# A change to a kernel

A Trainium2 kernel in raw Bass. Each change is traced through the code before it is run; then its result is given, and at the end why.

## The inputs

From the reference program:

~~~python
kernel_name = 'mk_macaron_d1_jaxref_r8_9aa959'
~~~

The reference program's inputs, by name, type and shape:

~~~text
L0_attn_x: float32 [8, 512, 128]
L0_attn_w_q: float32 [128, 128]
L0_attn_w_k: float32 [128, 32]
L0_attn_w_v: float32 [128, 32]
L0_attn_w_o: float32 [128, 128]
L0_ffn_ln1_w: float32 [128]
L0_ffn_ln1_b: float32 [128]
L0_ffn_w_qkv: float32 [128, 384]
L0_ffn_w_proj: float32 [128, 128]
L0_ffn_ln2_w: float32 [128]
L0_ffn_ln2_b: float32 [128]
L0_ffn_gate_w: float32 [128, 8]
L0_ffn_gate_b: float32 [8]
L0_ffn_w1: float32 [8, 128, 512]
L0_ffn_w2: float32 [8, 512, 128]
~~~

## The kernel

This version passes the check below. Parts that the changes do not touch are left out, as marked.

~~~python
from collections import namedtuple
from contextlib import ExitStack
import numpy as np
import concourse.bass as bass
from concourse import mybir
F32 = mybir.dt.float32
F32R = mybir.dt.float32r
U32 = mybir.dt.uint32
ALU = mybir.AluOpType
ACT = mybir.ActivationFunctionType
AX = mybir.AxisListType
P = 128
B, S, D = 8, 512, 128
H, HD = 16, 8
QT = S // P
NT = B * QT
G, J = 4, 4
NG = B * G
KV = 4
E, HID = 8, 512
HT = HID // P
V1 = HD + 1
NBLK = NT + E
# ... lines 24 to 40 left out
REGION = NT * P + P
def wait(eng, sem, value):
    if isinstance(value, int) and value <= 0:
        return
    eng.wait_ge(sem, value)
# ... lines 46 to 48 left out
def cols(tile, start, n):
    return tile[:, bass.ds(start, n)]
# ... lines 51 to 65 left out
def inverse_root(eng, link, c, value, out):
    half, odd = c.root[:, 0:QT], c.root[:, QT:2 * QT]
    link(eng.tensor_scalar(half, value, EPS, None, ALU.add))
    link(eng.tensor_tensor(out, half, c.minus_half[:, :], ALU.pow))
    link(eng.tensor_tensor(odd, out, out, ALU.mult))
    link(eng.tensor_tensor(odd, odd, half, ALU.mult))
    link(eng.tensor_scalar(odd, odd, -0.5, 1.5, ALU.mult, ALU.add))
    link(eng.tensor_tensor(out, out, odd, ALU.mult))
def chain(eng, sem):
    count = [0]
    def link(ins):
        count[0] += 1
        ins.then_inc(sem, 1)
        eng.wait_ge(sem, count[0])
# ... lines 80 to 84 left out
def load_x(sp, c, a, b):
    sp.dma_start(by_token(cols(c.X, b * S, S)), a["x"][b].rearrange("(t p) d -> p t d", p=P)).then_inc(c.x_loaded[b], 16)
def setup(nc, c, a):
    with ExitStack() as ctx:
# ... lines 89 to 104 left out
        def _(pool):
            nc.gpsimd.memset(c.ident[:, :], 0.0)
            nc.gpsimd.memset(c.upper[:, :], 1.0)
            nc.gpsimd.memset(c.minus_half[:, :], -0.5)
            nc.gpsimd.memset(c.ones[:, :], 1.0)
            nc.gpsimd.memset(c.before[:, 0:E], 0.0)
# ... lines 111 to 113 left out
            nc.gpsimd.iota(c.rows[:, :, D].bitcast(U32), pattern=[[P, NT]], base=0, channel_multiplier=1)
            nc.gpsimd.iota(c.empty[:, :, D].bitcast(U32), pattern=[[P, 2 * E]], base=NT * P, channel_multiplier=1)
            nc.gpsimd.affine_select(out=c.ident[:, :], in_=c.ident[:, :], compare_op=ALU.not_equal, fill=1.0,
                                    base=0, pattern=[[-1, P]], channel_multiplier=1)
            nc.gpsimd.affine_select(out=c.upper[:, :], in_=c.upper[:, :], compare_op=ALU.is_gt, fill=0.0,
                                    base=0, pattern=[[1, P]], channel_multiplier=-1)
            nc.gpsimd.iota(c.blocks_i[:, :], pattern=[[1, NBLK]], base=0, channel_multiplier=0)
            nc.gpsimd.iota(c.thresh_i[:, :], pattern=[[P, NT]], base=0, channel_multiplier=0)
# ... lines 122 to 128 left out
        def _(dve):
# ... lines 130 to 134 left out
            nc.vector.tensor_copy(c.down[:, :], c.down_i[:, :])
            nc.vector.tensor_copy(c.first[:, :], c.first_i[:, :])
# ... lines 137 to 144 left out
def later_loads(c, a):
    loads = [(c.w1[:, e * HID:(e + 1) * HID], a["w1"][e]) for e in range(E)]
    loads += [(cols(c.w2, e * HID, HID).rearrange("p (k n) -> p k n", k=HT), a["w2"][e].rearrange("(k p) n -> p k n", p=P))
# ... lines 148 to 158 left out
Turn = namedtuple("Turn", "first end engine done")
CONSUMER = {"max": "dve", "rows": "dve", "out": "dve", "gate": "dve", "z": "act", "q": "act", "qs": "act", "k": "act",
            "ks": "act", "v": "act", "a": "act", "proj": "act", "n": "act", "rank": "act"}
BETWEEN = (((-4, 0),), ((-4, 2), (-3, 0), (-3, 2)), ((-2, 0),), ((-2, 2),))
class Plan:
    def __init__(self, kinds):
        self.kinds = kinds
        self.last = G * len(kinds)
# ... lines 167 to 176 left out
        for n in range(self.last):
            for kt in range(QT):
                if n + AHEAD < self.last:
                    self.put([("max", n + AHEAD, kt, j) for j in range(J)])
                self.group(n, kt)
        for n in range(self.last, self.last + 8):
            self.both(n)
    def ffn(self, b):
        return self.kinds[b]
    def has(self, b):
        return 0 <= b < len(self.kinds)
    def attended(self, n):
        f = len(self.kinds) - 1
        if n == self.last + 1:
            return f
        return (n - 7) // G if n % G == 3 and 0 <= (n - 7) // G < f else None
    def renormed(self, n):
        f = len(self.kinds) - 2
        if n == self.last + 2:
            return f
        g = (n - 9) // G
        return g if n % G == 1 and self.has(g) and g != f and self.ffn(g) else None
    def ranked(self, n):
# ... lines 200 to 209 stand in the diff
            return f
        g = (n - 8) // G
        return g if n % G == 0 and 0 <= g < f and self.ffn(g) else None
    def put(self, names):
        for i, name in enumerate(names):
            width = 1 + (i == len(names) - 1 and len(names) % 2)
            engine = CONSUMER[name[0]]
            first = len(self.release)
            self.done[engine] += width
            self.turns[name] = Turn(first, first + width, engine, self.done[engine])
            self.release += [(engine, self.done[engine])] * width
# ... lines 221 to 223 left out
    def slot(self, n, kt):
        names = []
        r = n % G
        if kt == 0 and self.ranked(n) is not None:
            names += [("rank", self.ranked(n))]
        if self.attended(n) is not None:
            names += [("a" if kt == 0 else "proj", self.attended(n))]
        if self.renormed(n) is not None:
            names += [("n" if kt == 0 else "gate", self.renormed(n))]
        if r == 0 and self.has((n + 8) // G):
            names += [("z" if kt == 0 else "q", (n + 8) // G)]
        if r == 1 and self.has((n + 7) // G) and not self.ffn((n + 7) // G):
            names += [("qs" if kt == 0 else "k", (n + 7) // G)]
        if r == 2 and self.has((n + 6) // G):
            b = (n + 6) // G
            names += [("v" if kt else "k" if self.ffn(b) else "ks", b)]
        return names
    def group(self, n, kt):
        names = []
        if kt == 0 and 1 <= n + 1 < self.last:
            names += [("rows", n + 1)]
        if kt == 2 and 1 <= n <= self.last:
            names += [("out", n - 1)]
        if kt in (0, 2):
            names += self.slot(n, kt)
        self.groups[n, kt] = names
        self.put(names)
    def both(self, n):
        self.group(n, 0)
        self.group(n, 2)
def stream(nc, c, a, label, kinds):
    plan = Plan(kinds)
    turns, last = plan.turns, plan.last
    nb = len(kinds)
    first_ffn = kinds.index(True)
    gathers = label > 0
# ... lines 260 to 266 stand in the diff
        prob = c.work[:, :].rearrange("p (r j n) -> p r j n", r=4, j=J)
        q4, k4 = (v[:, :].rearrange("p (s a n) -> p s a n", s=SLOTS, a=PAIRS) for v in (c.Q, c.K))
        v4 = c.V[:, :].rearrange("p (b k g j e) -> p b k g j e", b=VSLOTS, k=QT, g=G, j=J)
        full, hi, lo = ([v[:, i * S:(i + 1) * S] for i in range(2)] for v in (c.full, c.hi, c.lo))
        def outputs(f):
            return c.rows[:, f % B * QT:(f % B + 1) * QT, 0:D]
        def tokens(tile, b):
            return cols(tile, b % B * S, S)
        def parts(j):
            r = TILE * (j % 2)
            return slice(r, r + TILE)
        def mcol(n, j, qt):
# ... lines 279 to 281 left out
        def released(eng, *name):
            t = turns[name]
            eng.wait_ge(s.freed if t.engine == "dve" else s.evacuated, t.done)
        def stored(eng, i, b):
# ... lines 286 to 288 left out
            wait(eng, s.stored[i], size * (b - 1))
        def store(eng, i, b, done, parts):
            at = b % B * G
            for part in parts:
                for copy in range(2 - i):
                    r = HD * ((2 - i) * part + copy)
                    eng.dma_start((c.q_scratch, c.k_scratch)[i][at:at + G, :, r:r + HD, :].rearrange("g t d n -> (g t) (d n)"),
# ... lines 296 to 303 left out
        def combine_batch(eng, link, done, b):
            n, y, x = outputs(b), by_token(tokens(c.Y, b)), by_token(tokens(c.X, b))
            link(eng.tensor_tensor(n, n, y, ALU.add))
            link(eng.tensor_scalar(n, n, 0.5, None, ALU.mult))
            done(eng.tensor_tensor(x, x, n, ALU.add))
        def norm_batch(eng, link, b, root):
            r, both = c.rstd[:, 0:QT], c.rstd[:, QT:2 * QT]
            mean, var = c.moments[:, 0, :, 0], c.moments[:, 0, :, 1]
            x, y, n = by_token(tokens(c.X, b)), by_token(tokens(c.Y, b)), by_token(c.normed[:, :])
            root(var, r)
            link(eng.tensor_tensor(n, x, each(mean), ALU.subtract))
            if plan.ffn(b):
                link(eng.tensor_tensor(y, n, each(r), ALU.mult))
                link(eng.tensor_tensor(both, r, r, ALU.mult))
                link(eng.tensor_tensor(both, both, var, ALU.mult))
                root(both, r)
                eng.tensor_tensor(n, y, each(r), ALU.mult).then_inc(s.normed, 1)
            else:
                eng.tensor_tensor(n, n, each(r), ALU.mult).then_inc(s.normed, 1)
        def te(x):
            return x.rearrange("p (t e) -> p t e", e=E)
        def inner(x, n):
            return x.rearrange("p (a o) -> p a o", o=1).broadcast_to((P, x.shape[1], n))
        def outer(x, n):
            return x.rearrange("p (o a) -> p o a", o=1).broadcast_to((P, n, x.shape[1]))
        def sum_experts(eng, link, out, x, temp):
            four, two = (temp[:, a:b].rearrange("p (t e) -> p t e", t=QT) for a, b in ((76, 92), (92, 100)))
            link(eng.tensor_tensor(four, te(x)[:, :, 0:4], te(x)[:, :, 4:8], ALU.add))
            link(eng.tensor_tensor(two, four[:, :, 0:2], four[:, :, 2:4], ALU.add))
            link(eng.tensor_tensor(out, two[:, :, 0], two[:, :, 1], ALU.add))
        def prior(t):
            return cols(c.before, t * E, E)
        def count(eng, link, f):
            i = f - first_ffn
            eng.wait_ge(s.onehot, i + 1)
            wait(eng, s.chosen, i)
            onehot = cols(c.onehot, i % 2 * QT * E, QT * E)
            for t in range(QT):
                ins = eng.tensor_tensor(prior(QT * i + t + 1), prior(QT * i + t), onehot[:, t * E:(t + 1) * E], ALU.add)
                if t < QT - 1:
                    link(ins)
            ins.then_inc(s.chosen, 1)
# ... lines 346 to 355 stand in the diff
        def rotate_batch(eng, link, i):
            link(eng.tensor_tensor(full[i], full[i], c.cos[:, :], ALU.mult))
            link(eng.tensor_tensor(c.swap[:, :], c.swap[:, :], c.sin[:, :], ALU.mult))
            eng.tensor_tensor(full[i], full[i], c.swap[:, :], ALU.add).then_inc(s.roped, 1)
        def whole_ready(eng, i, b):
            if plan.ffn(b):
                released(eng, "k" if i else "q", b)
            else:
                eng.wait_ge(s.hi, 2 * b + i + 1)
        def write_tails(eng, half):
            eng.wait_ge(s.tabled, 1)
            for expert in range(half, E, 2):
                row = eng.value_load(c.tail_at[0:1, expert:expert + 1], min_val=0, max_val=E * REGION - P)
                eng.dma_start(c.sorted_x[bass.ds(row, P), :], c.empty[:, expert, :]).then_inc(s.tails, 16)
        @block.sync
        def _(sp):
            def load(n):
# ... lines 373 to 375 left out
                if n == 1 or n % G == 0:
                    stored(sp, 0, n // G + 1)
# ... lines 378 to 380 left out
                if n == 1 or n % G == 0:
                    stored(sp, 1, n // G + 1)
# ... lines 383 to 387 left out
            def rows_of_max(n):
                g = n % SLOTS
                if n:
                    released(sp, "rows", n)
                else:
                    sp.wait_ge(s.first, 2)
# ... lines 394 to 398 left out
            if gathers:
                for b in range(EARLY + 1):
                    load_outputs(sp, c, b, s.gathered[b])
# ... lines 402 to 422 left out
            for n in range(last):
                if n + 1 < last:
                    rows_of_max(n + 1)
                if n + 4 < last:
# ... lines 427 to 432 left out
            for g in range(SLOTS):
                sp.wait_ge(s.max_rows[g], 32 * len(range(g, last, SLOTS)))
# ... lines 435 to 437 left out
            sp.wait_ge(s.tails, 16 * E)
        @block.gpsimd
        def _(pool):
            link = chain(pool, s.links)
            r = c.rstd[:, 0:QT]
            def combine_outputs(b):
                pool.wait_ge(s.gathered[b], 16)
# ... lines 445 to 451 left out
            def norm_again(f):
                i = f - first_ffn
# ... lines 454 to 458 left out
                nc.gpsimd.tensor_tensor(n, n, each(r), ALU.mult).then_inc(s.renormed, 1)
                pool.wait_ge(s.renormed, i + 1)
            def scatter(f):
                i = f - first_ffn
                pool.wait_ge(s.located, i + 1)
                for t in range(QT * i, QT * (i + 1)):
                    nc.gpsimd.indirect_dma_start(
                        c.sorted_x[:, :], bass.IndirectOffsetOnAxis(ap=c.pos[:, t:t + 1], axis=0),
                        c.rows[:, t, :], None).then_inc(s.scattered, 16)
            def rotate(i, b):
                released(pool, "ks" if i else "qs", b)
                rotate_batch(nc.gpsimd, link, i)
            def low_part(i, b):
                whole_ready(pool, i, b)
                stored(pool, i, b)
                nc.gpsimd.tensor_tensor(lo[i].bitcast(F32R), full[i], hi[i], ALU.subtract).then_inc(s.lo[i], 1)
                pool.wait_ge(s.lo[i], b + 1)
                store(pool, i, b, s.stored[i], (0, 1))
            def add(f):
                released(pool, "proj", f)
                res = tokens(c.Y if plan.ffn(f) else c.X, f)
                nc.gpsimd.tensor_tensor(res, res, c.added[:, :], ALU.add).then_inc(s.added, 1)
                pool.wait_ge(s.added, f + 1)
            if label == 0:
                nc.gpsimd.memset(c.K[:, :].bitcast(F32), -1.0).then_inc(c.k_clear, 1)
                nc.gpsimd.memset(c.V[:, :], 1.0).then_inc(c.v_clear, 1)
            if gathers:
                combine_outputs(EARLY)
            for n in range(-4, last + 8):
                k = n % G
                if plan.normed_again(n) is not None:
# ... lines 490 to 506 stand in the diff
                    b = (n + 7) // G
                    if b and plan.has(b) and plan.ffn(b):
                        low_part(0, b)
                    elif b and plan.has(b):
                        rotate(0, b)
                    if gathers and EARLY < (n + 11) // G < B:
                        combine_outputs((n + 11) // G)
                if k == 2:
                    b = (n + 6) // G
                    if b and plan.has(b) and plan.ffn(b):
                        low_part(1, b)
# ... lines 518 to 524 stand in the diff
                    if (n + 9) // G > EARLY and plan.has((n + 9) // G):
                        norm((n + 9) // G)
                if plan.attended(n) is not None:
                    add(plan.attended(n))
            pool.wait_ge(s.scattered, 16 * NT)
        @block.tensor
        def _(pe):
            def bank_for(*name):
                t = turns[name]
                for u in range(t.first, t.end):
                    if u >= RING:
                        engine, done = plan.release[u - RING]
                        pe.wait_ge(s.freed if engine == "dve" else s.evacuated, done)
                return ring[t.first % RING]
            def fill(ins, *name):
                t = turns[name]
                ins.then_inc(s.filled, t.end - t.first)
            def max_score(n, qt, j):
                bank = bank_for("max", n, qt, j)
                fill(nc.tensor.matmul(bank, q4[parts(j), n % SLOTS, j // 2, qt * P:(qt + 1) * P],
                                      k4[parts(j), n % SLOTS, j // 2, :], start=True, stop=True), "max", n, qt, j)
            def turn_max(n):
                pe.wait_ge(s.split, n + 1)
                bank = bank_for("rows", n) if n else outp
# ... lines 549 to 551 left out
                else:
                    ins.then_inc(s.first, 1)
            def score(n, kt, j):
                x = (n * QT + kt) * J + (j ^ 1)
                wait(pe, s.probs, x - EXPS + 1)
                nc.tensor.matmul(scp[x % EXPS][:, :], k4[parts(j), n % SLOTS, j // 2, kt * P:(kt + 1) * P],
                                 q4[parts(j), n % SLOTS, j // 2, :], start=True, stop=True).then_inc(s.scores, 1)
            def weigh(n, kt, half):
                if half == 0:
                    pe.wait_ge(s.probs, (n * QT + kt + 1) * J)
                    if kt == 0:
                        wait(pe, s.out_copied, n)
                    if kt == 0 and n % G == 0:
                        released(pe, "v", n // G)
# ... lines 566 to 571 left out
            def turn_out(n):
                bank = bank_for("out", n)
# ... lines 574 to 577 left out
            def turn_normed(b):
                bank = bank_for("z", b)
# ... lines 580 to 583 left out
            def project(kind, b):
                if kind in ("q", "k"):
                    w = c.wqk if plan.ffn(b) else c.wqk_mid
# ... lines 587 to 589 left out
                bank = bank_for(kind, b)
                released(pe, "z", b)
                fill(nc.tensor.matmul(bank, w[:, i * D:(i + 1) * D], c.zT[:, :], start=True, stop=True), kind, b)
            def project_v(b):
                wv, nv = (c.wv_ffn, D) if plan.ffn(b) else (c.wv, KV * HD)
                bank = bank_for("v", b)
                released(pe, "z", b)
# ... lines 597 to 600 left out
            def turn_attended(f):
                bank = bank_for("a", f)
                released(pe, "out", G * f + G - 1)
# ... lines 604 to 607 left out
            def project_out(f):
                bank = bank_for("proj", f)
                released(pe, "a", f)
                if label == 0 and f == 0:
                    pe.wait_ge(c.late, 16 * c.late_loads)
                weight = c.wproj if plan.ffn(f) else c.wo
                for t in range(QT):
                    ins = nc.tensor.matmul(bank[:, t * P:(t + 1) * P], c.turned[:, t * P:(t + 1) * P], weight[:, :],
                                           start=True, stop=True)
                fill(ins, "proj", f)
            def turn_renormed(f):
                bank = bank_for("n", f)
                pe.wait_ge(s.renormed, f - first_ffn + 1)
                n = outputs(f)
                for t in range(QT):
                    ins = nc.tensor.transpose(bank[:, t * P:(t + 1) * P], n[:, t, :], c.ident[:, :])
                fill(ins, "n", f)
            def gate(f):
                bank = bank_for("gate", f)
                released(pe, "n", f)
# ... lines 628 to 641 stand in the diff
            def group(n, kt):
                for kind, i in plan.groups.get((n, kt), ()):
                    if kind == "rows":
                        turn_max(i)
                    elif kind == "rank":
                        rank(i)
                    elif kind == "out":
                        turn_out(i)
                    elif kind == "z":
                        turn_normed(i)
                    elif kind == "v":
                        project_v(i)
                    elif kind == "a":
                        turn_attended(i)
                    elif kind == "proj":
                        project_out(i)
                    elif kind == "n":
                        turn_renormed(i)
                    elif kind == "gate":
                        gate(i)
# ... lines 662 to 669 left out
            def step(n, kt):
                m = n + AHEAD
                if kt == 0:
                    pe.wait_ge(s.max_rows[n % SLOTS], 32 * (n // SLOTS + 1))
                    if m < last:
                        loaded(m)
                for half in range(2):
                    for i, j in enumerate((2 * half + 1, 2 * half)):
                        if half == 1:
                            score(n, kt, j)
                        if m < last:
# ... lines 681 to 685 left out
                    elif n:
# ... lines 687 to 702 left out
            for n in range(last):
                for kt in range(QT):
                    step(n, kt)
            for half in range(2):
                weigh(last - 1, QT - 1, half)
            for n in range(last, last + 8):
# ... lines 709 to 711 left out
        def _(act):
            def evacuated(ins, *name):
                t = turns[name]
                ins.then_inc(s.evacuated, t.end - t.first)
            def copy_out(n):
# ... lines 717 to 719 left out
                nc.scalar.activation(c.outT[:, :], outp[:, :], ACT.Copy).then_inc(s.out_copied, 1)
            def copy_z(b, bank):
                if b:
                    filled(act, "v", b - 1)
                if plan.ffn(b):
                    ins = nc.scalar.activation(c.zT[:, :], bank, ACT.Identity, bias=c.ln[:, 1:2], scale=c.ln[:, 0:1])
                else:
                    ins = nc.scalar.activation(c.zT[:, :], bank, ACT.Copy)
                evacuated(ins, "z", b)
            def copy_qk(kind, b, bank):
                i = int(kind[0] == "k")
                if len(kind) > 1:
                    wait(act, s.roped, 2 * b + i)
                    evacuated(nc.scalar.activation(c.swap[:, :], bank, ACT.Copy), kind, b)
                    return
                stored(act, i, b)
                ins = nc.scalar.activation(full[i], bank, ACT.Copy)
                if plan.ffn(b):
                    ins = nc.scalar.activation(hi[i].bitcast(F32R), bank, ACT.Copy)
                evacuated(ins, kind, b)
            def high_part(i, b):
                act.wait_ge(s.roped, 2 * b + i + 1)
                nc.scalar.activation(hi[i].bitcast(F32R), full[i], ACT.Copy).then_inc(s.hi, 1)
            def copy_v(b, bank):
                if label == 0 and b == 0:
                    act.wait_ge(c.v_clear, 1)
                v = cols(c.V, b % VSLOTS * VCOLS, VCOLS)
                if plan.ffn(b):
                    ins = nc.scalar.activation(v.rearrange("p (h e) -> p h e", e=V1)[:, :, 0:HD],
                                               bank.rearrange("p (h d) -> p h d", d=HD), ACT.Copy)
                else:
                    h = QT * G
                    ins = nc.scalar.activation(v.rearrange("p (h j e) -> p h j e", h=h, j=J)[:, :, :, 0:HD],
                                               bank[:, 0:h * HD].rearrange("p (h j d) -> p h j d", h=h, j=1)
                                               .broadcast_to((P, h, J, HD)), ACT.Copy)
                evacuated(ins, "v", b)
            def copy_attended(f, bank):
                if f == nb - 1:
                    filled(act, "gate", f - 2)
                elif f:
                    filled(act, "gate" if plan.ffn(f - 1) else "proj", f - 1)
                evacuated(nc.scalar.activation(c.turned[:, :], bank, ACT.Copy), "a", f)
            def copy_added(f, bank):
# ... lines 763 to 771 stand in the diff
                elif f == nb - 1:
                    filled(act, "gate", nb - 2)
                evacuated(nc.scalar.activation(c.turned[:, :], bank, ACT.Identity, bias=c.ln[:, 3:4],
                                               scale=c.ln[:, 2:3]), "n", f)
            def group(n, kt):
                if kt == 0 and n % G == 2 and plan.has((n + 6) // G) and not plan.ffn((n + 6) // G):
                    high_part(0, (n + 6) // G)
                if kt == 0 and n % G == 3 and plan.has((n + 5) // G) and not plan.ffn((n + 5) // G):
                    high_part(1, (n + 5) // G)
                for kind, i in plan.groups.get((n, kt), ()):
                    if CONSUMER[kind] != "act":
                        continue
                    filled(act, kind, i)
                    bank = ring[turns[kind, i].first % RING]
                    if kind == "z":
                        copy_z(i, bank)
                    elif kind == "v":
                        copy_v(i, bank)
                    elif kind == "a":
                        copy_attended(i, bank)
                    elif kind == "proj":
                        copy_added(i, bank)
                    elif kind == "n":
                        copy_renormed(i, bank)
                    elif kind == "rank":
# ... lines 797 to 808 left out
            def roots(b):
                for i in range(1 + plan.ffn(b)):
                    act.wait_ge(s.var_ready, sum(1 + plan.ffn(x) for x in range(b)) + i + 1)
# ... lines 812 to 827 left out
            for n in range(last):
                for kt in range(QT):
                    wait(act, s.pv, QT * n + kt - 3)
# ... lines 831 to 838 left out
            copy_out(last - 1)
            for n in range(last, last + 8):
# ... lines 841 to 844 left out
        def _(dve):
            def freed(ins, *name):
                t = turns[name]
                ins.then_inc(s.freed, t.end - t.first)
            def take_max(n, qt, half):
                j = 2 * half
                u = turns["max", n, qt, j].first
                filled(dve, "max", n, qt, j + 1)
                at = mcol(n, j, qt)
                k = u % RING
                nc.vector.tensor_reduce(c.maxima[:, at:at + 9:8],
                                        c.banks[:, k * S:(k + 2) * S].rearrange("p (m n) -> p m n", m=2),
                                        AX.X, ALU.max).then_inc(s.freed, 2)
            def split_max(n):
                released(dve, "max", n, QT - 1, J - 1)
                whole = cols(c.maxima, 16 * (n % 2), 16).rearrange("p (t m) -> p t m", t=2)
                parts = cols(c.split, 32 * (n % 2), 32).rearrange("p (t i m) -> p t i m", t=2, i=2)
# ... lines 862 to 865 left out
            def copy_rows(n):
                if n >= 2:
                    dve.wait_ge(s.max_rows[(n - 2) % SLOTS], 32 * ((n - 2) // SLOTS + 1))
                if n:
                    bank = ring[turns["rows", n].first % RING]
                    filled(dve, "rows", n)
                else:
                    bank = outp
                    dve.wait_ge(s.first, 1)
                ins = nc.vector.tensor_copy(cols(c.maxT, n % 2 * P, P), bank[0:32, 0:P])
                if n:
                    freed(ins, "rows", n)
                else:
                    ins.then_inc(s.first, 1)
            def normalise(n):
                filled(dve, "out", n)
                turned = ring[turns["out", n].first % RING].rearrange("p (t j r) -> p t j r", t=QT, j=J)
                rec = cols(c.recip, n % 2 * QT * J, QT * J).rearrange("p (t j) -> p t j", t=QT)
                nc.vector.reciprocal(rec, turned[:, :, :, HD]).then_inc(s.recip, 1)
                dve.wait_ge(s.recip, n + 1)
                dst = outputs(n // G).rearrange("p t (g j d) -> p t g j d", g=G, j=J)[:, :, n % G, :, :]
                freed(nc.vector.tensor_tensor(dst, turned[:, :, :, 0:HD],
                                              rec.rearrange("p t (j o) -> p t j o", o=1).broadcast_to((P, QT, J, HD)),
                                              ALU.mult), "out", n)
            def add_gate_bias(f):
                if label == 0 and f == 0:
                    dve.wait_ge(c.late, 16 * c.late_loads)
# ... lines 893 to 903 stand in the diff
                        copy_rows(i)
                    elif kind == "out":
# ... lines 906 to 913 stand in the diff
                        if i == nb - 1:
                            table()
            def statistics(which, src, tiles):
                for t in tiles:
                    ins = nc.vector.bn_stats(c.stats[:, which, t, :], src[:, t * D:(t + 1) * D])
                return ins
            def moments(which, i, ready):
                dve.wait_ge(s.stats[which], i + 1)
                wait(dve, ready, i)
                for t in range(QT):
                    ins = nc.vector.bn_aggr(c.moments[:, which, t, :], c.stats[:, which, t, :])
                ins.then_inc(s.moments[which], 1)
            def before_norm(b, kt):
                x = tokens(c.X, b)
                if kt == 2:
                    if gathers and b < B:
                        wait(dve, s.combined, b - EARLY + 1)
                    elif gathers:
# ... lines 932 to 934 left out
                    wait(dve, s.moments[0], b)
                    statistics(0, x, (0, 1))
                if kt == 3:
                    statistics(0, x, (2, 3)).then_inc(s.stats[0], 1)
                    moments(0, b, s.normed)
            def before_norm_again(f, kt):
                y, i = tokens(c.Y, f), f - first_ffn
                if kt == 0:
                    dve.wait_ge(s.added, f + 1)
                    wait(dve, s.moments[1], i)
                    statistics(1, y, (0, 1))
# ... lines 946 to 965 stand in the diff
                link(nc.vector.tensor_tensor(tail, total, c.first[:, :], ALU.add))
                nc.vector.tensor_copy(c.tail_at[:, :], tail[0:1, :]).then_inc(s.tabled, 1)
                nc.vector.memset(ones8, 1.0)
                link(nc.vector.tensor_tensor(big.rearrange("p (e t) -> p e t", e=E), inner(total, NT),
                                             outer(c.thresh[:, :], E), ALU.is_gt))
                link(nc.vector.tensor_reduce(nblk, big.rearrange("p (e t) -> p e t", e=E), AX.X, ALU.add))
                link(nc.vector.tensor_tensor_scan(ends, ones8, nblk, 0.0, ALU.mult, ALU.add))
                link(nc.vector.tensor_tensor(te(reached), inner(c.blocks[:, :], E), outer(ends, NBLK), ALU.is_ge))
                link(nc.vector.tensor_reduce(owner, te(reached), AX.X, ALU.add))
                link(nc.vector.tensor_tensor(te(whole), te(reached), outer(ends, NBLK), ALU.mult))
                link(nc.vector.tensor_reduce(done, te(whole), AX.X, ALU.max))
                link(nc.vector.tensor_tensor(done, c.blocks[:, :], done, ALU.subtract))
                link(nc.vector.tensor_scalar(done, done, float(P), None, ALU.mult))
                link(nc.vector.scalar_tensor_tensor(out=row, in0=owner, scalar=float(REGION), in1=done, op0=ALU.mult, op1=ALU.add))
                nc.vector.tensor_copy(c.row_at[:, :], row[0:1, :])
                link(nc.vector.tensor_scalar(owner, owner, float(E - 1), float(HID), ALU.min, ALU.mult))
                nc.vector.tensor_copy(c.expert_at[:, :], owner[0:1, :])
            def norms(n, kt):
                if n % G == 2 and plan.has((n + 10) // G):
                    before_norm((n + 10) // G, kt)
                if plan.normed_again(n) is not None:
                    before_norm_again(plan.normed_again(n), kt)
# ... lines 988 to 994 left out
            def rotate_first(i):
                released(dve, "ks" if i else "qs", 0)
# ... lines 997 to 1001 left out
            def root_first(value, out):
                roots[0] += 1
                nc.vector.tensor_scalar(c.root[:, 0:QT], value, EPS, None, ALU.add).then_inc(s.var_ready, 1)
                dve.wait_ge(s.std_ready, roots[0])
                link(nc.vector.reciprocal(out, c.root[:, QT:2 * QT]))
            def early(b):
                if gathers:
                    dve.wait_ge(s.gathered[b], 16)
# ... lines 1010 to 1019 left out
            for i in range(2):
                if not plan.ffn(0):
# ... lines 1022 to 1025 left out
                norms(-2, kt)
            all_maxima(0)
            split_max(0)
            copy_rows(0)
            all_maxima(1)
            split_max(1)
            for n in range(last):
                for kt in range(QT):
                    if n + AHEAD < last:
                        take_max(n + AHEAD, kt, 0)
                        take_max(n + AHEAD, kt, 1)
                        if kt == QT - 1:
# ... lines 1038 to 1047 stand in the diff
        s = sems(ctx, nc, f"e{stage}", "loaded:8 turned uT hidden gelu hidden_turned hT out out_copied stored:8")
        block = ctx.enter_context(nc.Block())
        w = c.work
        x_sb = [w[:, i * W:(i + 1) * W] for i in range(ring)]
        uT = [w[:, 1152 + i * P:1152 + (i + 1) * P] for i in range(2)]
        h_sb = [w[:, 1536 + i * HID:1536 + (i + 1) * HID] for i in range(2)]
        hT = [w[:, 2560 + i * HID:2560 + (i + 1) * HID] for i in range(2)]
        y_sb = [w[:, 3584 + i * D:3584 + (i + 1) * D] for i in range(ring)]
        Tp, hp, hTp, yp = [c.bank[0], c.bank[1]], [c.bank[2], c.bank[3]], [c.bank[4], c.bank[5]], [c.bank[6], c.bank[7]]
        @block.sync
        def _(sp):
            for i in range(NBLK):
                wait(sp, s.stored[i % ring], 16 * (i // ring))
# ... lines 1061 to 1063 left out
        def _(pool):
            for i in range(NBLK):
                pool.wait_ge(s.out_copied, i + 1)
                nc.gpsimd.indirect_dma_start(
                    c.by_token[:, :], bass.IndirectOffsetOnAxis(ap=x_sb[i % ring][:, D:D + 1].bitcast(U32), axis=0),
                    y_sb[i % ring], None).then_inc(s.stored[i % ring], 16)
            for r in range(ring):
                pool.wait_ge(s.stored[r], 16 * NBLK // ring)
        @block.tensor
        def _(pe):
            def expert(i):
                return pe.value_load(c.expert_at[0:1, i:i + 1], min_val=0, max_val=(E - 1) * HID)
            def turn(i):
                pe.wait_ge(s.loaded[i % ring], 16 * (i // ring + 1))
                wait(pe, s.uT, i - 1)
                nc.tensor.transpose(Tp[i % 2][:, 0:P], x_sb[i % ring][:, 0:D], c.ident[:, :]).then_inc(s.turned, 1)
            def hidden(i):
                at = expert(i)
                pe.wait_ge(s.uT, i + 1)
                wait(pe, s.gelu, i - 1)
                nc.tensor.matmul(hp[i % 2][:, :], uT[i % 2], cols(c.w1, at, HID), start=True, stop=True).then_inc(s.hidden, 1)
            def turn_hidden(i):
                pe.wait_ge(s.gelu, i + 1)
                wait(pe, s.hT, i - 1)
# ... lines 1088 to 1090 left out
            def output(i):
                at = expert(i)
                pe.wait_ge(s.hT, i + 1)
                wait(pe, s.out_copied, i - 1)
                for t in range(HT):
                    ins = nc.tensor.matmul(yp[i % 2][:, 0:D], hT[i % 2][:, t * P:(t + 1) * P], cols(c.w2, at + t * D, D),
# ... lines 1097 to 1111 left out
        def _(act):
            def affine(i):
                act.wait_ge(s.turned, i + 1)
                wait(act, s.hidden, i - 1)
                nc.scalar.activation(uT[i % 2], Tp[i % 2][:, 0:P], ACT.Identity, bias=c.ln[:, 3:4],
                                     scale=c.ln[:, 2:3]).then_inc(s.uT, 1)
            def gelu(i):
                act.wait_ge(s.hidden, i + 1)
                wait(act, s.hidden_turned, i - 1)
# ... lines 1121 to 1130 left out
        def _(dve):
            def copy_hidden(i):
                dve.wait_ge(s.hidden_turned, i + 1)
                wait(dve, s.out, i - 1)
                nc.vector.tensor_copy(hT[i % 2], hTp[i % 2][:, :]).then_inc(s.hT, 1)
            def copy_out(i):
                dve.wait_ge(s.out, i + 1)
                wait(dve, s.stored[i % ring], 16 * (i // ring))
# ... lines 1139 to 1144 left out
def finish(nc, c, out):
    with ExitStack() as ctx:
        s = sems(ctx, nc, "fin", "loaded:8 summed combined stored")
# ... lines 1148 to 1153 left out
        def _(dve):
            for b in range(B):
                dve.wait_ge(s.loaded[b], 16)
                n, y, x = c.rows[:, QT * b:QT * (b + 1), 0:D], by_token(cols(c.Y, b * S, S)), by_token(cols(c.X, b * S, S))
                nc.vector.tensor_tensor(n, n, y, ALU.add).then_inc(s.summed, 1)
                dve.wait_ge(s.summed, b + 1)
                nc.vector.scalar_tensor_tensor(out=x, in0=n, scalar=0.5, in1=x, op0=ALU.mult, op1=ALU.add)\
                    .then_inc(s.combined, 1)
        @block.scalar
        def _(act):
            for b in range(B):
                act.wait_ge(s.combined, b + 1)
                act.dma_start(out[b].rearrange("(t p) d -> p t d", p=P), by_token(cols(c.X, b * S, S))).then_inc(s.stored, 16)
            act.wait_ge(s.stored, 16 * B)
def build(nc, a, out):
    with ExitStack() as ctx:
        def sb(name, shape, dt=F32):
            return ctx.enter_context(nc.sbuf_tensor(name, shape, dt))
# ... lines 1172 to 1178 left out
        c.X, c.Y, c.N = sb("X", [P, B * S]), sb("Y", [P, B * S]), sb("N", [P, NT * W])
        c.rows = c.N[:, :].rearrange("p (t w) -> p t w", w=W)
        c.Q, c.K = (sb(n, [P, SLOTS * KSLOT], F32R) for n in ("Q", "K"))
        c.V = sb("V", [P, VSLOTS * VCOLS])
        c.work = sb("work", [P, QT * J * S])
        c.outT = sb("outT", [P, S])
        c.w1, c.w2 = sb("w1", [P, E * HID]), sb("w2", [P, E * HID])
        c.wqk, c.wv_ffn, c.wproj, c.wo = sb("wqk", [P, 2 * D]), sb("wv_ffn", [P, D]), sb("wproj", [P, D]), sb("wo", [P, D])
        c.wqk_mid, c.wqk_rot, c.wv = sb("wqk_mid", [P, 2 * D]), sb("wqk_rot", [P, 2 * D]), sb("wv", [P, KV * HD])
        c.gate_w, c.gate_b, c.ln = sb("gate_w_sb", [P, E]), sb("gate_b_sb", [P, E]), sb("ln", [P, 4])
        c.cos, c.sin = sb("cos_sb", [P, S]), sb("sin_sb", [P, S])
        c.stats, c.moments = sb("stats", [P, 2, QT, 6]), sb("moments", [P, 2, QT, 2])
        c.rstd, c.root, c.minus_half = sb("rstd", [P, 2 * QT]), sb("root", [P, 2 * QT]), sb("minus_half", [P, QT])
        c.normed, c.zT, c.swap, c.turned, c.added = (sb(n, [P, S]) for n in ("normed", "zT", "swap", "turned", "added"))
        c.full, c.hi, c.lo = (sb(n, [P, 2 * S]) for n in ("full", "hi", "lo"))
        c.zero = sb("zero", [P, KSLOT // 8])
        c.ident, c.upper, c.ones = sb("ident", [P, P]), sb("upper", [P, P]), sb("ones", [P, P])
        c.maxima = sb("maxima", [P, 32])
        c.split = sb("split", [P, 64], F32R)
# ... lines 1198 to 1204 stand in the diff
        whole = c.work[:, 0:NBLK + NT + 2 * E].bitcast(U32)
        c.blocks_i, c.thresh_i = whole[:, 0:NBLK], whole[:, NBLK:NBLK + NT]
        c.down_i, c.first_i = (whole[:, NBLK + NT + E * i:NBLK + NT + E * (i + 1)] for i in range(2))
        c.blocks, c.thresh, c.down = sb("blocks", [P, NBLK]), sb("thresh", [P, NT]), sb("down", [P, E])
        c.banks = banks = ctx.enter_context(nc.psum_tensor("banks", [P, 8 * 512], F32))
        c.bank = [banks[:, i * 512:(i + 1) * 512] for i in range(8)]
        c.q_scratch = nc.dram_tensor("q_scratch", [NG, 2, IMAGE, KSLOT], F32).ap()
        c.k_scratch = nc.dram_tensor("k_scratch", [NG, 2, 2 * HD, KSLOT], F32).ap()
        c.sorted_x = nc.dram_tensor("sorted_x", [E * REGION + E * P, W], F32).ap()
        c.by_token = nc.dram_tensor("by_token", [NT * P + 2 * E * P, D], F32).ap()
        setup(nc, c, a)
# ... lines 1216 to 1260 left out
~~~

## The check

Each version is built for the chip and then run in the instruction-level simulator with its race detector on. The run must end, and the outputs must be finite and agree with the reference within bounds. A version can fail by a data race, a semaphore race, a deadlock, NaN or inf, wrong values, a read of memory that it has not written, or a refusal by the build. The simulator fills memory that was never written with NaN and refuses most reads of bytes that still belong to an earlier tile.

## Change 1, to the kernel above

~~~diff
--- before.py
+++ after.py
@@ -200,10 +200,7 @@
         f = len(self.kinds) - 2
         if n == self.last + 3:
             return f
-        if n == self.last + 7:
-            return f + 1
-        g = (n - 11) // G
-        return g if n % G == 3 and 0 <= g < f and self.ffn(g) else None
+        return f + 1 if n == self.last + 7 else None
     def normed_again(self, n):
         f = len(self.kinds) - 1
         if n == self.last + 2:
@@ -260,7 +257,7 @@
     with ExitStack() as ctx:
         s = sems(ctx, nc, f"s{label}", "filled freed evacuated first max_hi split recip max_rows:5 q_loaded:5 k_loaded:5 "
                  "scores probs pv out_copied links dve_links first_stored:2 var_ready std_ready normed renormed stats:2 moments:2 added combined roped hi lo:2 "
-                 "stored:2 gathered:8 onehot chosen located scattered tabled tails")
+                 "stored:2 gathered:8 choices onehot chosen located scattered tabled tails")
         block = ctx.enter_context(nc.Block())
         ring, scp = c.bank[0:RING], c.bank[RING:RING + EXPS]
         outp = c.bank[7]
@@ -346,10 +343,10 @@
             eng.wait_ge(s.chosen, i + 1)
         def locate(eng, link, f, temp):
             i = f - first_ffn
-            released(eng, "rank", f)
+            released(eng, *(("gate", f + 1) if f < nb - 2 else ("rank", f)))
             place, total = temp[:, 40:40 + QT * E], temp[:, 72:72 + QT]
             onehot = cols(c.onehot, i % 2 * QT * E, QT * E)
-            link(eng.tensor_tensor(te(place), te(c.rank[:, 0:QT * E]), outer(c.first[:, :], QT), ALU.add))
+            link(eng.tensor_tensor(te(place), te(cols(c.rank, i % 2 * QT * E, QT * E)), outer(c.first[:, :], QT), ALU.add))
             link(eng.tensor_tensor(place, place, onehot, ALU.mult))
             sum_experts(eng, link, total, place, temp)
             eng.tensor_copy(c.pos[:, QT * i:QT * (i + 1)], total).then_inc(s.located, 1)
@@ -490,17 +487,12 @@
                     norm_again(plan.normed_again(n))
                 if k == 0 and gathers and EARLY < (n + 12) // G < B:
                     load_outputs(pool, c, (n + 12) // G, s.gathered[(n + 12) // G])
-                f = (n - 12) // G
-                if k == 0 and 0 <= f < nb - 2 and plan.ffn(f):
-                    locate(nc.gpsimd, link, f, c.temp[0])
-                    scatter(f)
                 if n == last + 3:
+                    locate(nc.gpsimd, link, nb - 3, c.temp[0])
+                    scatter(nb - 3)
                     scatter(nb - 2)
                 if n == last + 7:
                     scatter(nb - 1)
-                f = (n - 10) // G
-                if k == 2 and 0 <= f < nb - 2 and plan.ffn(f):
-                    count(nc.gpsimd, link, f)
                 if k == 1:
                     if n == -3:
                         norm(EARLY)
@@ -518,7 +510,14 @@
                     elif b and plan.has(b):
                         low_part(0, b)
                         rotate(1, b)
+                    f = (n - 14) // G
+                    if 0 <= f < nb - 3 and plan.ffn(f):
+                        locate(nc.gpsimd, link, f, c.temp[0])
+                        scatter(f)
                 if k == 3:
+                    f = (n - 11) // G
+                    if 0 <= f < nb - 2 and plan.ffn(f):
+                        count(nc.gpsimd, link, f)
                     b = (n + 5) // G
                     if b and plan.has(b) and not plan.ffn(b):
                         low_part(1, b)
@@ -628,14 +627,19 @@
                 for t in range(QT):
                     ins = nc.tensor.matmul(bank[:, t * E:(t + 1) * E], c.turned[:, t * P:(t + 1) * P], c.gate_w[:, :],
                                            start=True, stop=True)
+                if first_ffn < f < nb - 1:
+                    ins = ranks(bank[:, QT * E:2 * QT * E], f - 1)
                 fill(ins, "gate", f)
-            def rank(f):
+            def ranks(out, f):
                 i = f - first_ffn
-                bank = bank_for("rank", f)
                 pe.wait_ge(s.chosen, i + 1)
                 n = QT * E
-                nc.tensor.matmul(bank[:, 0:n], c.upper[:, :], cols(c.onehot, i % 2 * n, n), start=True, stop=False)
-                ins = nc.tensor.matmul(bank[:, 0:n], c.ones[:, :], cols(c.before, i * n, n), start=False, stop=True)
+                nc.tensor.matmul(out, c.upper[:, :], cols(c.onehot, i % 2 * n, n), start=True, stop=False)
+                return nc.tensor.matmul(out, c.ones[:, :], cols(c.before, i * n, n), start=False, stop=True)
+            def rank(f):
+                bank = bank_for("rank", f)
+                n = QT * E
+                ins = ranks(bank[:, 0:n], f)
                 if f == nb - 1:
                     ins = nc.tensor.matmul(bank[:, n:n + E], c.ones[:, :], prior(NT), start=True, stop=True)
                 fill(ins, "rank", f)
@@ -763,9 +767,13 @@
                 wait(act, s.added, f)
                 evacuated(nc.scalar.activation(c.added[:, :], bank, ACT.Copy), "proj", f)
             def copy_rank(f, bank):
-                wait(act, s.located, f - first_ffn)
-                n = QT * E + (E if f == nb - 1 else 0)
-                evacuated(nc.scalar.activation(c.rank[:, 0:n], bank[:, 0:n], ACT.Copy), "rank", f)
+                i = f - first_ffn
+                wait(act, s.located, i - 1)
+                n = QT * E
+                ins = nc.scalar.activation(cols(c.rank, i % 2 * n, n), bank[:, 0:n], ACT.Copy)
+                if f == nb - 1:
+                    ins = nc.scalar.activation(c.rank[:, 2 * n:2 * n + E], bank[:, n:n + E], ACT.Copy)
+                evacuated(ins, "rank", f)
             def copy_renormed(f, bank):
                 if f == nb - 2:
                     filled(act, "proj", nb - 1)
@@ -893,11 +901,15 @@
                 filled(dve, "gate", f)
                 i = f - first_ffn
                 bank = ring[turns["gate", f].first % RING]
-                freed(nc.vector.tensor_tensor(
+                ins = nc.vector.tensor_tensor(
                     cols(c.logits, i % 2 * QT * E, QT * E).rearrange("p (t e) -> p t e", t=QT),
                     bank[:, 0:QT * E].rearrange("p (t e) -> p t e", t=QT),
                     c.gate_b[:, :].rearrange("p (o e) -> p o e", o=1).broadcast_to((P, QT, E)),
-                    ALU.add), "gate", f)
+                    ALU.add)
+                if 0 < i and f < nb - 1:
+                    wait(dve, s.located, i - 2)
+                    ins = nc.vector.tensor_copy(cols(c.rank, (i - 1) % 2 * QT * E, QT * E), bank[:, QT * E:2 * QT * E])
+                freed(ins, "gate", f)
             def group(n, kt):
                 for kind, i in plan.groups.get((n, kt), ()):
                     if kind == "rows":
@@ -906,8 +918,9 @@
                         normalise(i)
                     elif kind == "gate":
                         add_gate_bias(i)
-                        choose(i)
                         if i >= nb - 2:
+                            for step in range(5):
+                                choose(i, step)
                             count(nc.vector, link, i)
                     elif kind == "rank" and i >= nb - 2:
                         locate(nc.vector, link, i, c.temp[1])
@@ -946,20 +959,32 @@
                 if kt == 1:
                     statistics(1, y, (2, 3)).then_inc(s.stats[1], 1)
                     moments(1, i, s.renormed)
-            def choose(f):
+            def choose(f, step):
                 i = f - first_ffn
-                released(dve, "gate", f)
-                wait(dve, s.located, i - 1)
+                wait(dve, s.choices, 4 * i + step)
                 lg, onehot = cols(c.logits, i % 2 * QT * E, QT * E), cols(c.onehot, i % 2 * QT * E, QT * E)
                 top, best, mask = c.temp[1][:, 0:QT], c.temp[1][:, QT:2 * QT], c.temp[1][:, 8:8 + QT * E]
-                link(nc.vector.tensor_reduce(top, te(lg), AX.X, ALU.max))
-                link(nc.vector.tensor_tensor(te(mask), te(lg), inner(top, E), ALU.is_equal))
-                link(nc.vector.tensor_tensor(te(mask), te(mask), outer(c.down[:, :], QT), ALU.mult))
-                link(nc.vector.tensor_reduce(best, te(mask), AX.X, ALU.max))
-                nc.vector.tensor_tensor(te(onehot), te(mask), inner(best, E), ALU.is_equal).then_inc(s.onehot, 1)
+                if step == 0:
+                    released(dve, "gate", f)
+                    wait(dve, s.onehot, i)
+                    nc.vector.tensor_reduce(top, te(lg), AX.X, ALU.max).then_inc(s.choices, 1)
+                elif step == 1:
+                    nc.vector.tensor_tensor(te(mask), te(lg), inner(top, E), ALU.is_equal).then_inc(s.choices, 1)
+                elif step == 2:
+                    nc.vector.tensor_tensor(te(mask), te(mask), outer(c.down[:, :], QT), ALU.mult).then_inc(s.choices, 1)
+                elif step == 3:
+                    nc.vector.tensor_reduce(best, te(mask), AX.X, ALU.max).then_inc(s.choices, 1)
+                else:
+                    wait(dve, s.located, i - 1)
+                    nc.vector.tensor_tensor(te(onehot), te(mask), inner(best, E), ALU.is_equal).then_inc(s.onehot, 1)
+            def choices(n, kt):
+                f, at = (n - 9) // G, QT * (n - 9) + kt
+                step = {3: 0, 4: 1, 5: 2, 8: 3, 9: 4}.get(at - QT * G * f)
+                if step is not None and 0 <= f < nb - 2 and plan.ffn(f):
+                    choose(f, step)
             def table():
                 w = c.work
-                total, big = c.rank[:, QT * E:QT * E + E], w[:, 0:E * NT]
+                total, big = c.rank[:, 2 * QT * E:2 * QT * E + E], w[:, 0:E * NT]
                 reached, whole = w[:, 512:512 + NBLK * E], w[:, 1024:1024 + NBLK * E]
                 nblk, ends, ones8, tail = (w[:, 1536 + E * i:1536 + E * (i + 1)] for i in range(4))
                 owner, done, row = (w[:, 1600 + NBLK * i:1600 + NBLK * (i + 1)] for i in range(3))
@@ -1038,10 +1063,12 @@
                             split_max(n + AHEAD)
                     group(n, kt)
                     norms(n, kt)
+                    choices(n, kt)
             for n in range(last, last + 8):
                 for kt in range(QT):
                     group(n, kt)
                     norms(n, kt)
+                    choices(n, kt)
 def experts(nc, c, stage):
     with ExitStack() as ctx:
         ring = 8
@@ -1198,7 +1225,7 @@
         c.maxT = sb("maxT", [32, 2 * P], F32R)
         c.warm = sb("warm", [P, 1])
         c.recip = sb("recip", [P, 2 * QT * J])
-        c.logits, c.onehot, c.rank = sb("logits", [P, 2 * QT * E]), sb("onehot", [P, 2 * QT * E]), sb("rank", [P, QT * E + E])
+        c.logits, c.onehot, c.rank = sb("logits", [P, 2 * QT * E]), sb("onehot", [P, 2 * QT * E]), sb("rank", [P, 2 * QT * E + E])
         c.before, c.empty, c.temp = sb("before", [P, (NT + 1) * E]), sb("empty", [P, 2 * E, W]), [sb(f"temp{i}", [P, 100]) for i in range(2)]
         c.pos, c.expert_at, c.row_at = sb("pos", [P, NT], U32), sb("expert_at", [1, NBLK], U32), sb("row_at", [1, NBLK], U32)
         c.tail_at, c.first = sb("tail_at", [1, E], U32), sb("first", [P, E])
~~~

### Trace

1. The hunks, in order.
- `ranked`: only `last+3` (nb-2) and `last+7` (nb-1) keep a "rank" turn.
- `sems`: new semaphore `choices`.
- `locate`: waits for "gate" f+1 when f < nb-2; reads slot `i % 2` of `c.rank`.
- Pool loop: `locate(nb-3)` and its scatter move to `last+3`; earlier locates go to k == 2 with f=(n-14)//G; `count` goes to k == 3 with f=(n-11)//G.
- PE `gate`: adds `ranks` of f-1 in columns 32..63 of its bank.
- ACT `copy_rank`: waits `located` for i-1 instead of i; two slots, totals at 64..71.
- DVE `add_gate_bias`: copies ranks into `c.rank`, waits `located` i-2.
- DVE `choose`: five steps counted by `choices`; new schedule `choices(n, kt)`.
- `table` and the allocation: `c.rank` grows to 72 columns.

2. Does the stepped `choose` keep its order? Steps 0 to 3 of index i wait for `4 * i + step`, then increment by one; step 4 waits for 4i+4 and increments `onehot`. Taking G=4 and QT=4, the map keys 3, 4, 5, 8, 9 fall at n=4f+9 kt 3, n=4f+10 kt 0 and 1, n=4f+11 kt 0 and 1. Gate f is consumed at n=4f+9 kt 2, so step 0 comes after it. For nb-3 step 4 falls at n=last-1, before gate nb-2 at last+2, so the five direct calls start at the right count. Step 0 waits `onehot` ≥ i, which covers the earlier reader of `mask` and `best`. All `choices` increments come from DVE in sequence. This place closes.

3. Can the count and the rank block each other? `count` f runs on pool at n=4f+11 and waits `onehot` i+1, which DVE produces in that same n. PE needs `chosen` i+1 in gate f+1 at n=4f+13. The first trip has gate first_ffn without ranks (`first_ffn < f`), the last has gate nb-2 with ranks of nb-3, counted at last-1. No cycle appears in the printed lines.

4. Does the second rank group hurt the gate result in the shared bank? `start=True` clears the has_written bits over the bank, not the data, as the Trainium skill's PSUM page states. The gate columns 0..31 are finished single matmuls; the ranks group uses 32..63, and its second matmul finds the bits set by its first. `fill` rides on the final matmul, and that page says MATMULs complete in program order. DVE reads both ranges before `freed`, whose increment sits on the later read. Width is 64 of 512 columns. Sound.

5. Are the slots of `c.rank` and `c.onehot` free when written in the steady state? `add_gate_bias` at index i writes slot (i-1)%2, last used by i-3; `wait(dve, s.located, i - 2)` means locates 0..i-3 are done. Step 4 writes onehot slot i%2, read by locate i-2; `located` ≥ i-1 covers it. For i=4: rank slot 1 held index 1, wait for 2; onehot slot 0 held index 2, wait for 3. Pool performs locate i-2 at n=4f+6 for f at index i, well before 4f+11. These waits are good as long as the increments of `located` arrive in index order.

6. Do they arrive in index order? `located` has two producers: pool for f ≤ nb-3, DVE for nb-2 and nb-1. With the eight FFN batches that `c.pos` [P, NT] and QT per index imply, nb-3, nb-2, nb-1 are indices 5, 6, 7. Pool performs locate(5) at last+3: `locate(nc.gpsimd, link, nb - 3, c.temp[0])`, after waiting for gate nb-2. DVE performs locate(6) in its group at last+3, kind "rank".
Before the change a link was `wait(act, s.located, f - first_ffn)`: ACT copied rank 6 only after `located` ≥ 6, hence after locate(5), and DVE waited for that copy. Now the line is `wait(act, s.located, i - 1)`, that is 5. Locate(5) is no longer covered.

7. Is there another path from pool's locate(5) to DVE's locate(6)? Rank 6 on PE waits `chosen` ≥ 7, from DVE's `count(6)`, which waits `chosen` ≥ 6 from pool's `count(5)` at last-1: earlier than locate(5) in pool's program. Choose(6) step 4 waits `located` ≥ 5. Gate bias 6 waits `located` ≥ 4. `locate` itself has only `released(eng, "rank", f)` and its links. The `bank_for` waits concern ACT and DVE counts, none of which follows locate(5), since that work starts only after gate 6 is freed. `norm_again` at last+2 precedes locate(5) on pool too. No printed edge orders the two.

8. What does the wait after locate(5) see? Before it, `located` is 5. Pool issues `eng.tensor_copy(c.pos[...], total).then_inc(s.located, 1)`, then `scatter(5)` does `pool.wait_ge(s.located, i + 1)`, value 6. DVE's locate(6) has its own increment, which may arrive first and satisfy the 6. Then no wait orders the indirect DMA's read of `c.pos[:, 20:24]` after pool's copy. Pool's instruction order does not replace the semaphore: the GPSIMD page of the Trainium skill says completion gates only what waits on the semaphore. So one wait may be met by either of two unordered increments, on different engines.

9. The same ambiguity reaches other waits. Choose(7) step 4 waits `located` ≥ 6, and copy_rank(7) waits 6 too; both can be met by DVE's locate(6) while pool's locate(5) still reads onehot slot 1 and rank slot 1, the slots they overwrite. Those are possible data races that follow from the same lost order. `scatter(nb - 2)` waits for 7, which needs both, so it is fine.

10. Remaining places: `table` reads totals at 64..71, where `copy_rank` for nb-1 writes them; 72 columns hold that. `temp[1]` uses 0..39 in choose and 40..99 in locate, without overlap. Pool locate uses `temp[0]`.

11. Weighing: the steady state is protected, but at the tail `located` gets unordered increments from pool and DVE around a wait for 6. The program lacks that edge on every schedule, whether or not timing exposes it. The forecast is a semaphore race report, ahead of the data races that depend on it.

Verdict before the run: it fails with a semaphore race (chance of passing: 10 in 100).

### Result

The version failed with a semaphore race.

~~~text
SemaphoreRace: Pool (I-1250) waits for semaphore $172 s0_located0 >= 6, which can be met by DVE (I-8027) (incremented it to 6) and also by Pool (I-1247) (incremented it to 7): on hardware the wait may pass after either.
~~~

## Trying a fix

Steps 6 to 8 found it: I-1250 is the wait for 6 in `scatter(5)`, Pool's I-1247 ends `locate(5)`, and DVE's I-8027 ends `locate(6)`. Making every `locate` wait for `located` to reach its own index restores the order and covers step 9.

~~~diff
--- before.py
+++ after.py
@@ -345,4 +345,5 @@
             i = f - first_ffn
             released(eng, *(("gate", f + 1) if f < nb - 2 else ("rank", f)))
+            wait(eng, s.located, i)
             place, total = temp[:, 40:40 + QT * E], temp[:, 72:72 + QT]
             onehot = cols(c.onehot, i % 2 * QT * E, QT * E)
~~~

DVE's `locate(6)` now waits for 6, which only Pool's `locate(5)` can supply, so its increment to 7 comes later. The later waits for 6 then also cover the reads of `locate(5)`. Pool needs gate 6, released at `last + 2`, and no DVE work behind the new wait, so no cycle appears. Earlier Pool locates meet counts already awaited by their scatters. A fault hidden in left-out lines is the remaining risk. Chance of passing: 88 in 100.

The patched version passed the check.

The run bears out the cause and the forecast. The new wait cures the fault: DVE's locate of index 6 cannot raise `located` before Pool's locate of index 5 has. A chip was not tried. The wait gives up the overlap of those two locates; in Pool's calls the wait adds nothing beyond the scatter before it. Raising the wait in `copy_rank` for `nb - 2` back to `i` would restore the same order through ACT; that was not run.

## Why change 1 failed

The rule that the message applies: among increments of 1, as those of `located` are, one that a wait did not count is safe only when ordered after the wait or after the increments it counted. Before the change, ACT's higher wait in `copy_rank` gave that order. On a chip the result could be wrong (not run): the overwrites named in step 9 are unordered with the reads of `locate(5)`.

The trace in hindsight. One clause of step 9 is false: in the failing version the wait of `scatter(nb - 2)` for 7 does not need both increments, since DVE's locates of indices 6 and 7 could meet it without Pool's (the waits before locate(7) ask only for 6). Every way to 7 includes locate(6), so the offsets that this scatter reads are still written. Steps 6 to 8 decided the case. The message confirms the index 5 that step 6 inferred, and that DVE's increment came first in that run. The overwrites named in step 9 (onehot and rank slot 1, index 7 against index 5) were not reported. The patched version does not have them: locate(6) waits for locate(5), so `located` ≥ 6 implies that index 5 is done. The failing result settles none of the steady-state closures by itself; the patched version supports them in the simulator only.

To carry over. When a change lowers or removes a wait on a counter that more than one engine increments, check whether that wait was what ordered the engines' increments at the handover, and list which increments can meet each remaining wait there.
